# A change to a kernel

A Trainium2 kernel in Tile for eight cores. Each change is traced through the code before it is run; then its result is given, and at the end why.

## The inputs

From the reference program:

~~~python
kernel_name = 'mk_perceiver_d1_seqx_r2_7561ce'
~~~

The reference program's inputs, by name, type and shape, before any split over the cores:

~~~text
x: bfloat16 [2, 128, 512]
ctx_1024: bfloat16 [2, 2048, 512]
L0_xattn_Wq: bfloat16 [512, 512]
L0_xattn_bq: bfloat16 [512]
L0_xattn_Wk: bfloat16 [512, 512]
L0_xattn_bk: bfloat16 [512]
L0_xattn_Wv: bfloat16 [512, 512]
L0_xattn_bv: bfloat16 [512]
L0_xattn_Wo: bfloat16 [512, 512]
L0_xattn_bo: bfloat16 [512]
L0_attn_W_Q: bfloat16 [512, 512]
L0_attn_W_K: bfloat16 [512, 512]
L0_attn_W_V: bfloat16 [512, 512]
L0_ffn_W_r: bfloat16 [512, 512]
L0_ffn_W_k: bfloat16 [512, 512]
L0_ffn_W_v: bfloat16 [512, 512]
L0_ffn_mu_r: bfloat16 [512]
L0_ffn_mu_k: bfloat16 [512]
~~~

## The kernel

This version passes the check below.

~~~python
import numpy as np
import ml_dtypes
import concourse.bass as bass
import concourse.tile as tile
from concourse import mybir
ALU = mybir.AluOpType
ACT = mybir.ActivationFunctionType
AX = mybir.AxisListType
ET = mybir.EngineType
BF = mybir.dt.bfloat16
F32 = mybir.dt.float32
I32 = mybir.dt.int32
RG = [list(range(8))]
SCALE = float(1.0 / np.sqrt(32.0))
EPS = 1e-5
SAFE = 36.0
TW = ("L0_attn_W_Q", "L0_attn_W_K", "L0_attn_W_V", "L0_ffn_W_r", "L0_ffn_W_k", "L0_ffn_W_v")
VECS = ("L0_xattn_bq", "L0_xattn_bk", "L0_xattn_bv", "L0_xattn_bo", "L0_ffn_mu_r", "L0_ffn_mu_k")
def input_shard_spec():
    spec = {w: (("core_b", "hbm"), "core_a") for w in TW}
    spec["ctx_1024"] = ("core_a", ("core_b", "hbm"), None)
    return spec
def _const_tables():
    n = np.arange(128)
    ident = (n[:, None] == n[None, :]).astype(np.float32)
    b, j, p8 = n // 32, (n // 8) % 4, n % 8
    perm = (n[:, None] == (j * 32 + b * 8 + p8)[None, :]).astype(np.float32)
    negm = np.where(n[:, None] % 8 == n[None, :] % 8, 0.0, -30000.0).astype(np.float32)
    blk = (n[:, None] // 32 == np.arange(4)[None, :]).astype(np.float32)
    big = np.concatenate([ident, blk, perm, negm], axis=1).astype(ml_dtypes.bfloat16)
    hal = np.ones((8, 128, 1), np.float32)
    hal[0] = 0.0
    return big, hal
def kernel(tc, ins, outs):
    nc = tc.nc
    out = outs[0]
    big_np, hal_np = _const_tables()
    c_big = nc.inline_tensor(big_np, name="c_big")
    c_hal = nc.inline_tensor(hal_np, name="c_hal")
    with (
        tc.sbuf_pool(name="sb", bufs=1) as sb,
        tc.psum_pool(name="ps", bufs=1) as ps,
        tc.manual_schedule(),
    ):
        def two(tag, name):
            return ps.tile([128, 2, 512], F32, name=name, tag=tag)
        def one(tag, name, dt=F32):
            return ps.tile([128, 512] if dt == F32 else [128, 1024], dt, name=name, tag=tag)
        def tl(shape, name, dt=BF, **kw):
            return sb.tile(shape, dt, name=name, **kw)
        junk = tl([128, 512], "junk")
        nc.vector.memset(junk[:], 0.0)
        xall = tl([128, 2, 512], "xall")
        ctxT = tl([128, 4, 512], "ctxT")
        wq = tl([128, 4, 512], "wq")
        wk = tl([128, 4, 512], "wk")
        wv = tl([128, 4, 512], "wv")
        wo = tl([128, 4, 512], "wo")
        w6 = tl([128, 6, 2, 128], "w6")
        veca = tl([8, 128], "veca")
        vecb = tl([16, 128], "vecb")
        ib = tl([128, 132], "ib")
        pn = tl([128, 256], "pn")
        hal = tl([128, 1], "hal", F32)
        xo = tl([32, 512], "xo")
        def w4(name, lo, hi):
            return ins[name].rearrange("(k p) f -> p k f", p=128)[:, :, lo:hi]
        nc.scalar.dma_start_transpose(out=ctxT[:], in_=ins["ctx_1024"][0])
        nc.scalar.preload_act_table_set("natural_log_exp_and_others")
        nc.sync.dma_start(out=xall[:], in_=ins["x"].rearrange("b q f -> q b f"))
        nc.sync.dma_start(out=ib[:], in_=c_big[:, 0:132])
        nc.sync.dma_start(out=wk[:, :, 0:256], in_=w4("L0_xattn_Wk", 0, 256))
        nc.sync.dma_start(out=wq[:, :, 0:256], in_=w4("L0_xattn_Wq", 0, 256))
        def vec_load(i):
            dst = veca[4 * i : 4 * i + 4, :] if i < 2 else vecb[4 * i - 8 : 4 * i - 4, :]
            nc.gpsimd.dma_start(out=dst, in_=ins[VECS[i]].rearrange("(a f) -> a f", a=4))
        vec_load(0)
        vec_load(1)
        nc.gpsimd.dma_start(out=wk[:, :, 256:512], in_=w4("L0_xattn_Wk", 256, 512))
        nc.gpsimd.dma_start(out=wq[:, :, 256:512], in_=w4("L0_xattn_Wq", 256, 512))
        nc.gpsimd.dma_start(out=wv[:], in_=w4("L0_xattn_Wv", 0, 512))
        for i in range(2, 6):
            vec_load(i)
        for i, w in enumerate(TW):
            nc.sync.dma_start_transpose(out=w6[:, i], in_=ins[w][:, :])
        pid_sp = nc.sync.partition_id()
        nc.sync.dma_start(out=wo[:], in_=w4("L0_xattn_Wo", 0, 512))
        nc.sync.dma_start(out=pn[:], in_=c_big[:, 132:388])
        for a in range(2):
            nc.sync.dma_start(out=xo[16 * a : 16 * a + 16, :], in_=ins["x"][a, bass.ds(pid_sp * 16, 16), :])
        nc.sync.dma_start(out=hal[:], in_=c_hal[bass.ds(pid_sp, 1), :, :].rearrange("a p f -> p (a f)"))
        ident = ib[:, 0:128]
        blk = ib[:, 128:132]
        perm = pn[:, 0:128]
        negm = pn[:, 128:256]
        ones = tl([128, 128], "ones")
        onem = tl([128, 128], "onem")
        onec = tl([128, 1], "onec", F32)
        ism = tl([128, 32], "ism")
        nc.gpsimd.memset(ones[:], 1.0)
        nc.gpsimd.memset(onem[:], 1.0 / 512.0)
        nc.gpsimd.memset(onec[:], 1.0)
        epsc = tl([128, 1], "epsc", F32)
        nc.vector.memset(epsc[:], EPS)
        pid_v = nc.vector.partition_id()
        prev = (pid_v + 7) % 8
        av = pid_v // 4
        wt = tl([128, 8, 12, 128], "wt")
        rcv = tl([128, 8, 128], "rcv")
        hrc = tl([128, 8, 10], "hrc")
        fin = tl([64, 8, 256], "fin")
        with tc.collective(
            replica_groups=RG, shared_outs=[wt[:], rcv[:], hrc[:], fin[:]], sems=5
        ) as cc:
            s_w0, s_a, s_w1, s_h, s_f = cc.sems
            def wbcast(h):
                inc = cc.remote_dma_broadcast_einops(
                    wt[:, :, 6 * h : 6 * h + 6, :],
                    w6[:, 3 * h : 3 * h + 3].rearrange("p w k d -> p (w k) d"),
                    remote_sem=(s_w0, s_w1)[h],
                    repeat="R p w f -> S p R w f",
                )
                cc.wait_inc((s_w0, s_w1)[h], inc, acquire=[wt[:, :, 6 * h : 6 * h + 6, :]])
            t = one("B0", "warm")
            for i in range(10):
                nc.tensor.matmul(t[:], lhsT=junk[:, 0:128], rhs=junk[:], start=True, stop=True)
            xb = xall[:, bass.ds(av, 1), :].rearrange("p a f -> p (a f)")
            st = tl([128, 6], "st", F32)
            mv = tl([128, 2], "mv", F32)
            nc.vector.bn_stats(st[:], xb)
            nc.vector.bn_aggr(mv[:], st[:])
            lv = tl([128, 1], "lv", F32)
            rs = tl([128, 1], "rs", F32)
            nc.scalar.activation(lv[:], mv[:, 1:2], ACT.Ln, bias=epsc[:])
            nc.scalar.activation(rs[:], lv[:], ACT.Exp, scale=-0.5)
            xn = tl([128, 512], "xn")
            nc.vector.tensor_scalar(xn[:], xb, mv[:, 0:1], rs[:], ALU.subtract, ALU.mult)
            vcol = tl([128, 24], "vcol", F32)
            bqs = tl([128, 4], "bqs", F32)
            t = one("T", "pveca", BF)
            nc.tensor.transpose(t[:, 0:8], veca[:, :], ident[0:8, 0:8])
            nc.vector.tensor_copy(vcol[:, 0:8], t[:, 0:8])
            nc.vector.tensor_scalar(bqs[:], vcol[:, 0:4], SCALE, None, ALU.mult)
            bk, bo = vcol[:, 4:8], vcol[:, 12:16]
            kT = tl([128, 4, 512], "kT")
            qT = tl([128, 4, 128], "qT")
            qa = tl([128, 4, 128], "qa")
            xnT = tl([128, 4, 128], "xnT")
            kmx = tl([128, 4], "kmx", F32)
            kbl = tl([128, 4, 4], "kbl")
            viob = tl([128, 4], "viob")
            vjk = tl([128, 4, 4], "vjk")
            cnt = tl([128, 4], "cnt", F32)
            safe = tl([128, 4], "safe", F32)
            slot = [0]
            def nxt():
                slot[0] += 1
                return "B%d" % (slot[0] % 3)
            kt_ = {}
            qt_ = {}
            def kproj(m, lo=0, hi=4):
                if lo == 0:
                    kt_[m] = one(nxt(), "k%d" % m)
                for k in range(lo, hi):
                    nc.tensor.matmul(
                        kt_[m][:],
                        lhsT=wk[:, k, m * 128 : (m + 1) * 128],
                        rhs=ctxT[:, k, :],
                        start=(k == 0),
                        stop=(k == 3),
                    )
            def kevac(m):
                if m < 2:
                    nc.scalar.activation(kT[:, m], kt_[m][:], ACT.Identity, bias=bk[:, m : m + 1])
                else:
                    nc.vector.tensor_scalar(kT[:, m], kt_[m][:], bk[:, m : m + 1], None, ALU.add)
            def kmax(m):
                nc.vector.tensor_reduce(
                    kmx[:, m : m + 1], kT[:, m], axis=AX.X, op=ALU.max, apply_absolute_value=True
                )
            def kblk(m):
                nc.vector.tensor_scalar(kbl[:, m], blk, kmx[:, m : m + 1], None, ALU.mult)
            def qproj(m):
                qt_[m] = one(nxt(), "q%d" % m)
                for k in range(4):
                    nc.tensor.matmul(
                        qt_[m][:, 0:128],
                        lhsT=wq[:, k, m * 128 : (m + 1) * 128],
                        rhs=xnT[:, k, :],
                        start=(k == 0),
                        stop=(k == 3),
                    )
            def qevac(m):
                nc.vector.tensor_scalar(qT[:, m], qt_[m][:, 0:128], SCALE, bqs[:, m : m + 1], ALU.mult, ALU.add)
            def qabs(m):
                nc.vector.scalar_tensor_tensor(qa[:, m], qT[:, m], -1.0, qT[:, m], ALU.mult, ALU.max)
            tb = one("T", "bnd")
            def bound(g):
                nc.tensor.matmul(
                    tb[:, 16 * g : 16 * g + 4], lhsT=qa[:, g, :], rhs=kbl[:, g, :], start=True, stop=True
                )
            def viol(g):
                nc.vector.tensor_scalar(
                    vjk[:, g], tb[:, 16 * g : 16 * g + 4], SAFE, 0.0, ALU.is_gt, ALU.max, accum_out=viob[:, g : g + 1]
                )
            def gate(g):
                nc.tensor.matmul(
                    tb[:, 16 * g + 8 : 16 * g + 9], lhsT=ones[:], rhs=viob[:, g : g + 1], start=True, stop=True
                )
            def safeg(g):
                nc.vector.tensor_scalar(safe[:, g : g + 1], tb[:, 16 * g + 8 : 16 * g + 9], 0.5, None, ALU.is_lt)
            pts = [tl([128, 4, 4, 128], "pt%d" % g) for g in range(4)]
            def scores(g, i):
                t = two("P%d" % i, "st%d%d" % (g, i))
                for kt in range(4):
                    for j in (2 * i, 2 * i + 1):
                        nc.tensor.matmul(
                            t[:, j % 2, kt * 128 : (kt + 1) * 128],
                            lhsT=kT[32 * j : 32 * j + 32, g, kt * 128 : (kt + 1) * 128],
                            rhs=qT[32 * j : 32 * j + 32, g, :],
                            start=True,
                            stop=True,
                        )
                return t
            def expo(g, i, t):
                nc.scalar.activation(
                    pts[g][:, 2 * i : 2 * i + 2].rearrange("p j k q -> p j (k q)"),
                    t[:],
                    ACT.Exp,
                    scale=safe[:, g : g + 1],
                )
            v = tl([128, 4, 512], "v")
            def vproj(s):
                t = one(nxt(), "v%d" % s)
                for k in range(4):
                    nc.tensor.matmul(
                        t[:],
                        lhsT=ctxT[:, k, s * 128 : (s + 1) * 128],
                        rhs=wv[:, k, :],
                        start=(k == 0),
                        stop=(k == 3),
                    )
                nc.vector.tensor_copy(v[:, s], t[:])
            snd = tl([128, 8, 2, 4, 16], "snd")
            def pv(g):
                for z in range(2):
                    t = one(nxt(), "pv%d%d" % (g, z))
                    for kt in range(4):
                        for j in range(4):
                            nc.tensor.matmul(
                                t[32 * j : 32 * j + 32, 0:128],
                                lhsT=ones[:, 0:32] if z else v[:, kt, g * 128 + 32 * j : g * 128 + 32 * j + 32],
                                rhs=pts[g][:, j, kt, :],
                                start=(kt == 0),
                                stop=(kt == 3),
                            )
                    dst, src = snd[:, :, z, g, :], t[:, 0:128].rearrange("p (s q) -> p s q", s=8)
                    if g == 3 and z:
                        nc.scalar.copy(dst, src)
                    else:
                        nc.vector.tensor_copy(dst, src)
            t = one(nxt(), "pxt", BF)
            for k in range(4):
                nc.tensor.transpose(t[:, k * 128 : (k + 1) * 128], xn[:, k * 128 : (k + 1) * 128], ident)
            nc.scalar.copy(xnT[:].rearrange("p a b -> p (a b)"), t[:, 0:512])
            sc = {}
            kproj(0)
            kevac(0)
            qproj(0)
            qevac(0)
            kproj(1)
            kevac(1)
            kmax(0)
            qabs(0)
            kblk(0)
            sc[0] = scores(0, 0)
            sc[1] = scores(0, 1)
            qproj(1)
            qevac(1)
            bound(0)
            viol(0)
            qabs(1)
            kproj(2, 0, 2)
            gate(0)
            safeg(0)
            expo(0, 0, sc[0])
            expo(0, 1, sc[1])
            kmax(1)
            kblk(1)
            kproj(2, 2, 4)
            qproj(2)
            bound(1)
            viol(1)
            kevac(2)
            kproj(3, 0, 2)
            gate(1)
            safeg(1)
            kmax(2)
            qevac(2)
            qabs(2)
            kblk(2)
            kproj(3, 2, 4)
            sc[0] = scores(1, 0)
            expo(1, 0, sc[0])
            qproj(3)
            bound(2)
            viol(2)
            kevac(3)
            gate(2)
            safeg(2)
            sc[1] = scores(1, 1)
            expo(1, 1, sc[1])
            kmax(3)
            qevac(3)
            qabs(3)
            kblk(3)
            vproj(0)
            bound(3)
            viol(3)
            sc[0] = scores(2, 0)
            expo(2, 0, sc[0])
            gate(3)
            safeg(3)
            vproj(1)
            sc[1] = scores(2, 1)
            expo(2, 1, sc[1])
            t = one(nxt(), "pvecb", BF)
            nc.tensor.transpose(t[:, 0:16], vecb[:, :], ident[0:16, 0:16])
            nc.vector.tensor_copy(vcol[:, 8:24], t[:, 0:16])
            vproj(2)
            sc[0] = scores(3, 0)
            expo(3, 0, sc[0])
            vproj(3)
            sc[1] = scores(3, 1)
            expo(3, 1, sc[1])
            mur, muk = vcol[:, 16:20], vcol[:, 20:24]
            omr = tl([128, 4], "omr", F32)
            omk = tl([128, 4], "omk", F32)
            bvb = tl([128, 4], "bvb")
            hsnd = tl([128, 10], "hsnd")
            nc.vector.tensor_copy(bvb[:], vcol[:, 8:12])
            nc.vector.tensor_scalar(omk[:], muk, -1.0, 1.0, ALU.mult, ALU.add)
            nc.vector.tensor_scalar(omr[:], mur, -1.0, 1.0, ALU.mult, ALU.add)
            nc.vector.memset(hsnd[:, 9:10], 0.0)
            nc.vector.tensor_reduce(cnt[:, 0:1], safe[:], axis=AX.X, op=ALU.min)
            nc.vector.tensor_scalar(omk[:], omk[:], hal[:], None, ALU.mult)
            nc.vector.tensor_scalar(omr[:], omr[:], hal[:], None, ALU.mult)
            nc.vector.tensor_scalar(hsnd[:, 8:9], cnt[:, 0:1], 0.5, None, ALU.is_lt)
            for g in range(4):
                pv(g)
            wbcast(0)
            inc_a = cc.remote_dma_broadcast_einops(
                rcv[:],
                snd[:].rearrange("p s z g q -> p s (z g q)"),
                remote_sem=s_a,
                rearrange="R p S f -> S p R f",
            )
            cc.wait_inc(s_a, inc_a, acquire=[rcv[:]])
            wbcast(1)
            def wtl(w):
                return lambda k, m: wt[:, 4 * (k // 2) + m, 2 * w + k % 2, :]
            def mm44(dst, lhs, rhs, start, stop=True):
                for m in range(4):
                    for k in range(4):
                        nc.tensor.matmul(
                            dst[:, m * 32 : (m + 1) * 32],
                            lhsT=lhs(k, m),
                            rhs=rhs[:, k],
                            start=start and k == 0,
                            stop=stop and k == 3 and (start or m == 3),
                        )
            def woT(k, m):
                return wo[:, k, m * 128 : (m + 1) * 128]
            t = one("T", "pbv")
            for m in range(4):
                for k in range(4):
                    nc.tensor.matmul(
                        t[:, m : m + 1], lhsT=woT(k, m), rhs=bvb[:, k : k + 1], start=(k == 0), stop=(k == 3)
                    )
            bsum = tl([128, 4], "bsum", F32)
            nc.vector.tensor_tensor(bsum[:], t[:, 0:4], bo, ALU.add)
            t = one("B0", "pxo", BF)
            for k in range(4):
                nc.tensor.transpose(t[:, k * 32 : (k + 1) * 32], xo[:, k * 128 : (k + 1) * 128], ident[0:32, 0:32])
            xpb = tl([128, 4, 32], "xpb", F32)
            nc.vector.tensor_tensor(
                xpb[:],
                t[:, 0:128].rearrange("p (a b) -> p a b", a=4),
                bsum[:].unsqueeze(2).to_broadcast([128, 4, 32]),
                ALU.add,
            )
            xhi = tl([128, 128], "xhi")
            xlo = tl([128, 128], "xlo")
            xpf = xpb[:].rearrange("p a b -> p (a b)")
            nc.vector.tensor_copy(xhi[:], xpf)
            nc.vector.tensor_tensor(xlo[:], xpf, xhi[:], ALU.subtract)
            res_t = one("B1", "res")
            res = res_t[:, 0:128]
            nc.tensor.matmul(res, lhsT=ident, rhs=xhi[:], start=True, stop=False)
            nc.tensor.matmul(res, lhsT=ident, rhs=xlo[:], start=False, stop=False)
            res2_t = one("B2", "res2")
            res2 = res2_t[:, 0:128]
            nc.tensor.matmul(res2, lhsT=ident, rhs=xhi[:], start=True, stop=False)
            nc.tensor.matmul(res2, lhsT=ident, rhs=xlo[:], start=False, stop=False)
            def qkv(dst, lhs, cols):
                lo, hi = cols
                for k in range(4):
                    for j in range(4):
                        nc.tensor.matmul(
                            dst[32 * j : 32 * j + 32, lo * 128 : hi * 128],
                            lhsT=lhs(k),
                            rhs=wt[:, 4 * (k // 2) : 4 * (k // 2) + 4, :, 32 * j : 32 * j + 32].rearrange(
                                "p m (w kk) d -> p kk w m d", kk=2
                            )[:, k % 2, lo:hi],
                            start=(k == 0),
                            stop=(k == 3),
                        )
            wsum = tl([128, 384], "wsum", F32)
            t = two("P0", "pws")
            qkv(t[:, 0], lambda k: ones[:, 0:32], (0, 3))
            nc.scalar.copy(wsum[:], t[:, 0, 0:384])
            for j in range(4):
                nc.gpsimd.tensor_copy(ism[32 * j : 32 * j + 32, :], ident[32 * j : 32 * j + 32, 32 * j : 32 * j + 32])
            rv = rcv[:].rearrange("p (a i) f -> p a i f", a=2)
            z1 = tl([128, 2, 2, 64], "z1")
            nc.vector.tensor_tensor(z1[:], rv[:, :, 0:2, 64:128], rv[:, :, 2:4, 64:128], ALU.add)
            z2 = tl([128, 2, 64], "z2", F32)
            nc.vector.tensor_tensor(z2[:], z1[:, :, 0], z1[:, :, 1], ALU.add)
            lz = tl([128, 128], "lz", F32)
            rz = tl([128, 128], "rz", F32)
            nc.scalar.activation(lz[:], z2[:].rearrange("p a f -> p (a f)"), ACT.Ln)
            nc.scalar.activation(rz[:], lz[:], ACT.Exp, scale=-1.0)
            o1 = tl([128, 2, 2, 64], "o1")
            nc.vector.tensor_tensor(o1[:], rv[:, :, 0:2, 0:64], rv[:, :, 2:4, 0:64], ALU.add)
            o2 = tl([128, 2, 64], "o2", F32)
            nc.vector.tensor_tensor(o2[:], o1[:, :, 0], o1[:, :, 1], ALU.add)
            atb = tl([128, 4, 32], "atb")
            nc.vector.tensor_tensor(
                atb[:].rearrange("p g (a q) -> p a g q", a=2),
                o2[:].rearrange("p a (g q) -> p a g q", g=4),
                rz[:].rearrange("p (a g q) -> p a g q", a=2, g=4),
                ALU.mult,
            )
            mm44(res, woT, atb, False)
            x1b = tl([128, 4, 32], "x1b")
            nc.vector.tensor_copy(x1b[:].rearrange("p a b -> p (a b)"), res)
            tst = one("T", "pst")
            for c in (0, 1):
                for k in range(4):
                    for j in range(4):
                        nc.tensor.matmul(
                            tst[32 * j : 32 * j + 32, 0:1] if c == 0 else tst[32 * j : 32 * j + 32, 32:64],
                            lhsT=x1b[:, k, :],
                            rhs=onem[:, 0:1] if c == 0 else x1b[:, k, :],
                            start=(k == 0),
                            stop=(k == 3),
                        )
            xl = lambda k: x1b[:, k, :]
            tK = one("B0", "pK")
            tQ = two("P0", "pQ")
            tV = two("P1", "pV")
            qkv(tK, xl, (1, 2))
            qkv(tQ[:, 0], xl, (0, 1))
            qkv(tV[:, 0], xl, (2, 3))
            mm44(res2, woT, atb, False, False)
            nmean = tl([128, 1], "nmean", F32)
            nc.vector.tensor_scalar(nmean[:], tst[:, 0:1], -1.0, None, ALU.mult)
            gj = tl([128, 32], "gj", F32)
            esq = tl([128, 1], "esq", F32)
            nc.vector.scalar_tensor_tensor(
                gj[:], tst[:, 32:64], 1.0 / 512.0, ism[:], ALU.mult, ALU.mult, accum_out=esq[:]
            )
            var1 = tl([128, 1], "var1", F32)
            nc.vector.tensor_scalar(var1[:], tst[:, 0:1], nmean[:], esq[:], ALU.mult, ALU.add)
            lv1 = tl([128, 1], "lv1", F32)
            rs1 = tl([128, 1], "rs1", F32)
            nc.scalar.activation(lv1[:], var1[:], ACT.Ln, bias=epsc[:])
            nc.scalar.activation(rs1[:], lv1[:], ACT.Exp, scale=-0.5)
            kc = tl([128, 128], "kc", F32)
            krow = tl([128, 4, 32], "krow")
            nc.vector.scalar_tensor_tensor(
                kc[:], wsum[:, 128:256], nmean[:], tK[:, 128:256], ALU.mult, ALU.add
            )
            nc.vector.tensor_scalar(krow[:].rearrange("p a b -> p (a b)"), kc[:], rs1[:], None, ALU.mult)
            qc = tl([128, 4, 32], "qc", F32)
            nc.vector.scalar_tensor_tensor(
                qc[:].rearrange("p a b -> p (a b)"), wsum[:, 0:128], nmean[:], tQ[:, 0, 0:128], ALU.mult, ALU.add
            )
            qm = tl([128, 4], "qm", F32)
            nc.vector.tensor_reduce(qm[:], qc[:], axis=AX.X, op=ALU.max)
            qs = tl([128, 4, 32], "qs", F32)
            nc.vector.tensor_tensor(qs[:], qc[:], qm[:].unsqueeze(2).to_broadcast([128, 4, 32]), ALU.subtract)
            qe = tl([128, 4, 32], "qe", F32)
            nc.scalar.activation(qe[:], qs[:], ACT.Exp, scale=rs1[:])
            vrow = tl([128, 4, 32], "vrow")
            nc.vector.scalar_tensor_tensor(
                vrow[:].rearrange("p a b -> p (a b)"),
                wsum[:, 256:384],
                nmean[:],
                tV[:, 0, 256:384],
                ALU.mult,
                ALU.add,
            )
            tk = one("B0", "ptk")
            tvp = one("T", "ptv")
            for hq in range(4):
                for b in range(4):
                    nc.tensor.matmul(
                        tk[32 * b : 32 * b + 32, 32 * hq : 32 * hq + 32],
                        lhsT=krow[:, hq, :],
                        rhs=perm[:, 32 * b : 32 * b + 32],
                        start=True,
                        stop=True,
                    )
            tkv = tk[:, 0:128].rearrange("p (h q) -> p h q", q=8)
            km = tl([128, 8], "km", F32)
            nc.vector.tensor_reduce(km[:], tkv.rearrange("p h q -> p q h"), axis=AX.X, op=ALU.max)
            ks = tl([128, 16, 8], "ks", F32)
            nc.vector.tensor_tensor(ks[:], tkv, km[:].unsqueeze(1).to_broadcast([128, 16, 8]), ALU.subtract)
            ke = tl([128, 16, 8], "ke")
            nc.scalar.activation(ke[:], ks[:], ACT.Exp)
            qsum = tl([128, 4], "qsum", F32)
            nc.vector.tensor_reduce(qsum[:], qe[:], axis=AX.X, op=ALU.add)
            qr = tl([128, 4], "qr", F32)
            nc.vector.reciprocal(qr[:], qsum[:])
            qn = tl([128, 4, 32], "qn")
            nc.vector.scalar_tensor_tensor(
                qn[:], qe[:], rs1[:], qr[:].unsqueeze(2).to_broadcast([128, 4, 32]), ALU.mult, ALU.mult
            )
            for b in range(4):
                for hq in range(4):
                    nc.tensor.matmul(
                        tvp[32 * hq : 32 * hq + 32, 32 * b : 32 * b + 32],
                        lhsT=perm[:, 32 * b : 32 * b + 32],
                        rhs=vrow[:, hq, :],
                        start=True,
                        stop=True,
                    )
            vb = tl([128, 4, 32], "vb")
            nc.scalar.copy(vb[:].rearrange("p a b -> p (a b)"), tvp[:, 0:128])
            tq = one("B1", "ptq")
            for hq in range(4):
                for b in range(4):
                    nc.tensor.matmul(
                        tq[32 * b : 32 * b + 32, 32 * hq : 32 * hq + 32],
                        lhsT=qn[:, hq, :],
                        rhs=perm[:, 32 * b : 32 * b + 32],
                        start=True,
                        stop=True,
                    )
            ta = [two("P%d" % i, "pa%d" % i) for i in range(2)]
            for b in range(4):
                nc.tensor.matmul(ta[b // 2][:, b % 2, 0:128], lhsT=ident, rhs=negm, start=True, stop=False)
            ksum = tl([128, 8], "ksum", F32)
            nc.vector.tensor_reduce(ksum[:], ke[:].rearrange("p h q -> p q h"), axis=AX.X, op=ALU.add)
            kr = tl([128, 8], "kr", F32)
            nc.vector.reciprocal(kr[:], ksum[:])
            qb = tl([128, 16, 8], "qb")
            nc.vector.tensor_tensor(
                qb[:],
                tq[:, 0:128].rearrange("p (h q) -> p h q", q=8),
                kr[:].unsqueeze(1).to_broadcast([128, 16, 8]),
                ALU.mult,
            )
            kef = ke[:].rearrange("p h q -> p (h q)")
            qbf = qb[:].rearrange("p h q -> p (h q)")
            for b in range(4):
                nc.tensor.matmul(
                    ta[b // 2][:, b % 2, 0:128],
                    lhsT=kef[32 * b : 32 * b + 32, :],
                    rhs=qbf[32 * b : 32 * b + 32, :],
                    start=False,
                    stop=True,
                )
            am = tl([128, 4, 128], "am")
            nc.vector.tensor_scalar(am[:, 0:2], ta[0][:, :, 0:128], 0.0, None, ALU.max)
            nc.scalar.activation(am[:, 2:4], ta[1][:, :, 0:128], ACT.Relu)
            for b in range(4):
                for j in range(4):
                    nc.tensor.matmul(
                        res2[32 * j : 32 * j + 32, :].rearrange("p (h b q) -> p b h q", h=4, b=4)[:, b],
                        lhsT=vb[:, b, :],
                        rhs=am[:, b].rearrange("p (h j q) -> p j h q", h=4, j=4)[:, j],
                        start=False,
                        stop=(b == 3),
                    )
            x2b = tl([128, 4, 32], "x2b")
            sq2 = tl([128, 4, 32], "sq2")
            nc.vector.tensor_copy(x2b[:].rearrange("p a b -> p (a b)"), res2)
            nc.scalar.activation(sq2[:].rearrange("p a b -> p (a b)"), res2, ACT.Square)
            tl2 = one("B0", "pl2")
            for o, src in ((0, x2b), (1, sq2)):
                for k in range(4):
                    nc.tensor.matmul(
                        tl2[:, 32 * o : 32 * o + 32],
                        lhsT=onem[:],
                        rhs=src[:, k, :],
                        start=(k == 0),
                        stop=(k == 3),
                    )
            ty = one("B1", "pty")
            nc.tensor.matmul(ty[0:64, 0:256], lhsT=ident[:, 0:64], rhs=junk[:, 0:256], start=True, stop=False)
            x2p = tl([128, 2, 2, 16, 2], "x2p")
            nc.gpsimd.tensor_copy(
                x2p[:].rearrange("p l a q h -> p h l a q"),
                x2b[:].rearrange("p (h l) (a q) -> p h l a q", h=2, a=2),
            )
            def rows(src, stop):
                for l in range(2):
                    for a in range(2):
                        nc.tensor.matmul(
                            ty[32 * a : 32 * a + 32, l * 128 : l * 128 + 128],
                            lhsT=src[:, l, a].rearrange("p q h -> p (q h)"),
                            rhs=ident,
                            start=False,
                            stop=(stop and l == 1),
                        )
            msq = tl([128, 32], "msq", F32)
            nc.scalar.activation(msq[:], tl2[:, 0:32], ACT.Square)
            var2 = tl([128, 32], "var2", F32)
            nc.vector.tensor_tensor(var2[:], tl2[:, 32:64], msq[:], ALU.subtract)
            lv2 = tl([128, 32], "lv2", F32)
            rs2 = tl([128, 32], "rs2")
            nc.scalar.activation(lv2[:], var2[:], ACT.Ln, bias=epsc[:])
            nc.scalar.activation(rs2[:], lv2[:], ACT.Exp, scale=-0.5)
            xc = tl([128, 4, 32], "xc")
            nc.vector.tensor_tensor(
                xc[:], x2b[:], tl2[:, 0:32].unsqueeze(1).to_broadcast([128, 4, 32]), ALU.subtract
            )
            mixed = {}
            for nm_, mu in (("r", mur), ("k", muk)):
                a_ = tl([128, 4, 32], "a" + nm_)
                b_ = tl([128, 4, 32], "b" + nm_)
                nc.vector.tensor_tensor(a_[:], xc[:], mu.unsqueeze(2).to_broadcast([128, 4, 32]), ALU.mult)
                mixed[nm_] = (a_, b_)
            nc.vector.tensor_tensor(
                hsnd[:, 0:8].rearrange("p (k a) -> p k a", a=2),
                xc[:].rearrange("p k (a q) -> p k a q", a=2)[:, :, :, 15],
                rs2[:].rearrange("p (a q) -> p a q", a=2)[:, :, 15].unsqueeze(1).to_broadcast([128, 4, 2]),
                ALU.mult,
            )
            inc_h = cc.remote_dma_broadcast_einops(hrc[:], hsnd[:], remote_sem=s_h, repeat="R p f -> S p R f")
            cc.wait_inc(s_h, inc_h, acquire=[hrc[:]])
            rb = rs2[:].unsqueeze(1).to_broadcast([128, 4, 32])
            xa = {}
            xp = {}
            for nm_ in ("r", "k"):
                a_, b_ = mixed[nm_]
                xa[nm_] = tl([128, 4, 32], "xa" + nm_)
                nc.vector.tensor_tensor(xa[nm_][:], a_[:], rb, ALU.mult)
            xs = tl([128, 4, 32], "xs")
            nc.vector.tensor_tensor(xs[:], xc[:], rb, ALU.mult)
            for nm_ in ("r", "k"):
                xp[nm_] = tl([128, 4, 2, 16], "xp" + nm_)
                nc.vector.tensor_tensor(
                    xp[nm_][:, :, :, 1:16],
                    xs[:].rearrange("p k (a q) -> p k a q", a=2)[:, :, :, 0:15],
                    xa[nm_][:].rearrange("p k (a q) -> p k a q", a=2)[:, :, :, 0:15],
                    ALU.subtract,
                )
            tr = two("P0", "pfr")
            tkf = two("P1", "pfk")
            tf = {1: tr[:, 0], 0: tkf[:, 0]}
            for i in range(2):
                nc.tensor.matmul(tf[i][:, 0:128], lhsT=ident, rhs=junk[:, 0:128], start=True, stop=False)
            mm44(tf[1], wtl(3), xa["r"], False, False)
            mm44(tf[0], wtl(4), xa["k"], False, False)
            hv = hrc[:, bass.ds(prev, 1), 0:8].rearrange("p r (k a) -> p (r k) a", a=2)
            for nm_, om in (("r", omr), ("k", omk)):
                nc.vector.tensor_tensor(
                    xp[nm_][:, :, :, 0], hv, om[:].unsqueeze(2).to_broadcast([128, 4, 2]), ALU.mult
                )
            def mm44b(dst, w, src):
                for m in range(4):
                    for k in range(4):
                        nc.tensor.matmul(
                            dst[:, m * 32 : (m + 1) * 32],
                            lhsT=wtl(w)(k, m),
                            rhs=src[:, k].rearrange("p a q -> p (a q)"),
                            start=False,
                            stop=(k == 3 and m == 3),
                        )
            mm44b(tf[1], 3, xp["r"])
            mm44b(tf[0], 4, xp["k"])
            eh = tl([128, 128], "eh", F32)
            nc.vector.tensor_scalar(eh[:], tf[1][:, 0:128], -43.0, None, ALU.max)
            krl = tl([128, 128], "krl")
            nc.scalar.activation(krl[:], tf[0][:, 0:128], ACT.Relu)
            ka = tl([128, 4, 32], "ka")
            nc.vector.tensor_tensor(ka[:].rearrange("p a b -> p (a b)"), krl[:], krl[:], ALU.mult)
            e1 = tl([128, 128], "e1", F32)
            e2 = tl([128, 128], "e2", F32)
            rg = tl([128, 128], "rg", F32)
            nc.scalar.activation(e1[:], eh[:], ACT.Exp, scale=-1.0)
            nc.scalar.activation(e2[:], e1[:], ACT.Ln, bias=onec[:])
            nc.scalar.activation(rg[:], e2[:], ACT.Exp, scale=-1.0)
            tv = one("T", "pfv")
            mm44(tv, wtl(5), ka, True)
            rows(x2p, False)
            yb = tl([128, 2, 2, 16, 2], "yb")
            nc.vector.tensor_tensor(
                yb[:].rearrange("p l a q h -> p h l a q"),
                tv[:, 0:128].rearrange("p (h l a q) -> p h l a q", h=2, l=2, a=2),
                rg[:].rearrange("p (h l a q) -> p h l a q", h=2, l=2, a=2),
                ALU.mult,
            )
            rows(yb, True)
            yo = tl([64, 256], "yo")
            nc.vector.tensor_copy(yo[:], ty[0:64, 0:256])
            inc_f = cc.remote_dma_broadcast_einops(fin[:], yo[:], remote_sem=s_f, repeat="R p f -> S p R f")
            cc.wait_inc(s_f, inc_f, acquire=[fin[:]])
        for a in range(2):
            (nc.sync, nc.scalar)[a].dma_start(
                out=out[a].rearrange("(r q) (h f) -> (q h) r f", q=16, h=2),
                in_=fin[32 * a : 32 * a + 32],
            )
~~~

## The check

Each version is built for the chip and then run in the instruction-level simulator with its race detector on. The run must end, and the outputs must be finite and agree with the reference within bounds. A version can fail by a data race, a semaphore race, a deadlock, NaN or inf, wrong values, a read of memory that it has not written, or a refusal by the build. The simulator fills memory that was never written with NaN and refuses most reads of bytes that still belong to an earlier tile. Tile gives a tile its slot at its first write; tiles of one tag take their slots in the order in which the code first writes them, while other ready work may be reordered; a deadlock over slots is found when the kernel is built.

## Change 1, to the kernel above

~~~diff
--- before.py
+++ after.py
@@ -193,6 +193,9 @@
             def qevac(m):
                 nc.vector.tensor_scalar(qT[:, m], qt_[m][:, 0:128], SCALE, bqs[:, m : m + 1], ALU.mult, ALU.add)
             def qabs(m):
+                if m < 2:
+                    nc.scalar.activation(qa[:, m], qT[:, m], ACT.Abs)
+                    return
                 nc.vector.scalar_tensor_tensor(qa[:, m], qT[:, m], -1.0, qT[:, m], ALU.mult, ALU.max)
             tb = one("T", "bnd")
             def bound(g):
@@ -230,109 +233,122 @@
                     scale=safe[:, g : g + 1],
                 )
             v = tl([128, 4, 512], "v")
-            def vproj(s):
-                t = one(nxt(), "v%d" % s)
-                for k in range(4):
-                    nc.tensor.matmul(
-                        t[:],
+            vt_ = {}
+            def vproj(s, lo=0, hi=4):
+                if lo == 0:
+                    vt_[s] = one(nxt(), "v%d" % s)
+                for k in range(lo, hi):
+                    nc.tensor.matmul(
+                        vt_[s][:],
                         lhsT=ctxT[:, k, s * 128 : (s + 1) * 128],
                         rhs=wv[:, k, :],
                         start=(k == 0),
                         stop=(k == 3),
                     )
-                nc.vector.tensor_copy(v[:, s], t[:])
+            def vevac(s):
+                nc.vector.tensor_copy(v[:, s], vt_[s][:])
             snd = tl([128, 8, 2, 4, 16], "snd")
-            def pv(g):
-                for z in range(2):
-                    t = one(nxt(), "pv%d%d" % (g, z))
-                    for kt in range(4):
-                        for j in range(4):
-                            nc.tensor.matmul(
-                                t[32 * j : 32 * j + 32, 0:128],
-                                lhsT=ones[:, 0:32] if z else v[:, kt, g * 128 + 32 * j : g * 128 + 32 * j + 32],
-                                rhs=pts[g][:, j, kt, :],
-                                start=(kt == 0),
-                                stop=(kt == 3),
-                            )
-                    dst, src = snd[:, :, z, g, :], t[:, 0:128].rearrange("p (s q) -> p s q", s=8)
-                    if g == 3 and z:
-                        nc.scalar.copy(dst, src)
-                    else:
-                        nc.vector.tensor_copy(dst, src)
+            def pv(g, z, eng):
+                t = one(nxt(), "pv%d%d" % (g, z))
+                for kt in range(4):
+                    for j in range(4):
+                        nc.tensor.matmul(
+                            t[32 * j : 32 * j + 32, 0:128],
+                            lhsT=ones[:, 0:32] if z else v[:, kt, g * 128 + 32 * j : g * 128 + 32 * j + 32],
+                            rhs=pts[g][:, j, kt, :],
+                            start=(kt == 0),
+                            stop=(kt == 3),
+                        )
+                dst, src = snd[:, :, z, g, :], t[:, 0:128].rearrange("p (s q) -> p s q", s=8)
+                if eng == "a":
+                    nc.scalar.copy(dst, src)
+                else:
+                    nc.vector.tensor_copy(dst, src)
             t = one(nxt(), "pxt", BF)
             for k in range(4):
                 nc.tensor.transpose(t[:, k * 128 : (k + 1) * 128], xn[:, k * 128 : (k + 1) * 128], ident)
             nc.scalar.copy(xnT[:].rearrange("p a b -> p (a b)"), t[:, 0:512])
             sc = {}
+            def sc_exp(g, i):
+                expo(g, i, scores(g, i))
             kproj(0)
             kevac(0)
             qproj(0)
             qevac(0)
+            qabs(0)
             kproj(1)
             kevac(1)
             kmax(0)
-            qabs(0)
+            qproj(1)
+            qevac(1)
+            qabs(1)
             kblk(0)
             sc[0] = scores(0, 0)
             sc[1] = scores(0, 1)
-            qproj(1)
-            qevac(1)
             bound(0)
             viol(0)
-            qabs(1)
             kproj(2, 0, 2)
             gate(0)
             safeg(0)
             expo(0, 0, sc[0])
             expo(0, 1, sc[1])
+            kproj(2, 2, 4)
             kmax(1)
             kblk(1)
-            kproj(2, 2, 4)
             qproj(2)
+            kproj(3, 0, 2)
             bound(1)
+            kevac(2)
             viol(1)
-            kevac(2)
-            kproj(3, 0, 2)
+            qevac(2)
+            kproj(3, 2, 4)
+            sc_exp(1, 0)
             gate(1)
             safeg(1)
+            qproj(3)
             kmax(2)
-            qevac(2)
             qabs(2)
             kblk(2)
-            kproj(3, 2, 4)
-            sc[0] = scores(1, 0)
-            expo(1, 0, sc[0])
-            qproj(3)
+            sc_exp(1, 1)
+            vproj(0, 0, 2)
             bound(2)
+            kevac(3)
             viol(2)
-            kevac(3)
+            qevac(3)
+            vproj(0, 2, 4)
+            sc_exp(2, 0)
             gate(2)
             safeg(2)
-            sc[1] = scores(1, 1)
-            expo(1, 1, sc[1])
             kmax(3)
-            qevac(3)
             qabs(3)
             kblk(3)
-            vproj(0)
+            vproj(1, 0, 2)
+            sc_exp(2, 1)
+            vproj(1, 2, 4)
             bound(3)
+            vevac(0)
             viol(3)
-            sc[0] = scores(2, 0)
-            expo(2, 0, sc[0])
+            vproj(2, 0, 2)
+            sc_exp(3, 0)
             gate(3)
             safeg(3)
-            vproj(1)
-            sc[1] = scores(2, 1)
-            expo(2, 1, sc[1])
-            t = one(nxt(), "pvecb", BF)
+            vevac(1)
+            vproj(2, 2, 4)
+            vevac(2)
+            sc_exp(3, 1)
+            vproj(3)
+            vevac(3)
+            pv(0, 1, "v")
+            pv(1, 1, "v")
+            pv(2, 1, "v")
+            pv(0, 0, "v")
+            pv(1, 0, "v")
+            pv(2, 0, "v")
+            pv(3, 1, "a")
+            pv(3, 0, "v")
+            t = one("T", "pvecb", BF)
             nc.tensor.transpose(t[:, 0:16], vecb[:, :], ident[0:16, 0:16])
             nc.vector.tensor_copy(vcol[:, 8:24], t[:, 0:16])
-            vproj(2)
-            sc[0] = scores(3, 0)
-            expo(3, 0, sc[0])
-            vproj(3)
-            sc[1] = scores(3, 1)
-            expo(3, 1, sc[1])
             mur, muk = vcol[:, 16:20], vcol[:, 20:24]
             omr = tl([128, 4], "omr", F32)
             omk = tl([128, 4], "omk", F32)
@@ -346,8 +362,6 @@
             nc.vector.tensor_scalar(omk[:], omk[:], hal[:], None, ALU.mult)
             nc.vector.tensor_scalar(omr[:], omr[:], hal[:], None, ALU.mult)
             nc.vector.tensor_scalar(hsnd[:, 8:9], cnt[:, 0:1], 0.5, None, ALU.is_lt)
-            for g in range(4):
-                pv(g)
             wbcast(0)
             inc_a = cc.remote_dma_broadcast_einops(
                 rcv[:],
@@ -371,37 +385,6 @@
                         )
             def woT(k, m):
                 return wo[:, k, m * 128 : (m + 1) * 128]
-            t = one("T", "pbv")
-            for m in range(4):
-                for k in range(4):
-                    nc.tensor.matmul(
-                        t[:, m : m + 1], lhsT=woT(k, m), rhs=bvb[:, k : k + 1], start=(k == 0), stop=(k == 3)
-                    )
-            bsum = tl([128, 4], "bsum", F32)
-            nc.vector.tensor_tensor(bsum[:], t[:, 0:4], bo, ALU.add)
-            t = one("B0", "pxo", BF)
-            for k in range(4):
-                nc.tensor.transpose(t[:, k * 32 : (k + 1) * 32], xo[:, k * 128 : (k + 1) * 128], ident[0:32, 0:32])
-            xpb = tl([128, 4, 32], "xpb", F32)
-            nc.vector.tensor_tensor(
-                xpb[:],
-                t[:, 0:128].rearrange("p (a b) -> p a b", a=4),
-                bsum[:].unsqueeze(2).to_broadcast([128, 4, 32]),
-                ALU.add,
-            )
-            xhi = tl([128, 128], "xhi")
-            xlo = tl([128, 128], "xlo")
-            xpf = xpb[:].rearrange("p a b -> p (a b)")
-            nc.vector.tensor_copy(xhi[:], xpf)
-            nc.vector.tensor_tensor(xlo[:], xpf, xhi[:], ALU.subtract)
-            res_t = one("B1", "res")
-            res = res_t[:, 0:128]
-            nc.tensor.matmul(res, lhsT=ident, rhs=xhi[:], start=True, stop=False)
-            nc.tensor.matmul(res, lhsT=ident, rhs=xlo[:], start=False, stop=False)
-            res2_t = one("B2", "res2")
-            res2 = res2_t[:, 0:128]
-            nc.tensor.matmul(res2, lhsT=ident, rhs=xhi[:], start=True, stop=False)
-            nc.tensor.matmul(res2, lhsT=ident, rhs=xlo[:], start=False, stop=False)
             def qkv(dst, lhs, cols):
                 lo, hi = cols
                 for k in range(4):
@@ -419,6 +402,37 @@
             t = two("P0", "pws")
             qkv(t[:, 0], lambda k: ones[:, 0:32], (0, 3))
             nc.scalar.copy(wsum[:], t[:, 0, 0:384])
+            t = one("T", "pbv")
+            for m in range(4):
+                for k in range(4):
+                    nc.tensor.matmul(
+                        t[:, m : m + 1], lhsT=woT(k, m), rhs=bvb[:, k : k + 1], start=(k == 0), stop=(k == 3)
+                    )
+            bsum = tl([128, 4], "bsum", F32)
+            nc.vector.tensor_tensor(bsum[:], t[:, 0:4], bo, ALU.add)
+            t = one("B0", "pxo", BF)
+            for k in range(4):
+                nc.tensor.transpose(t[:, k * 32 : (k + 1) * 32], xo[:, k * 128 : (k + 1) * 128], ident[0:32, 0:32])
+            xpb = tl([128, 4, 32], "xpb", F32)
+            nc.vector.tensor_tensor(
+                xpb[:],
+                t[:, 0:128].rearrange("p (a b) -> p a b", a=4),
+                bsum[:].unsqueeze(2).to_broadcast([128, 4, 32]),
+                ALU.add,
+            )
+            xhi = tl([128, 128], "xhi")
+            xlo = tl([128, 128], "xlo")
+            xpf = xpb[:].rearrange("p a b -> p (a b)")
+            nc.vector.tensor_copy(xhi[:], xpf)
+            nc.vector.tensor_tensor(xlo[:], xpf, xhi[:], ALU.subtract)
+            res_t = one("B1", "res")
+            res = res_t[:, 0:128]
+            nc.tensor.matmul(res, lhsT=ident, rhs=xhi[:], start=True, stop=False)
+            nc.tensor.matmul(res, lhsT=ident, rhs=xlo[:], start=False, stop=False)
+            res2_t = one("B2", "res2")
+            res2 = res2_t[:, 0:128]
+            nc.tensor.matmul(res2, lhsT=ident, rhs=xhi[:], start=True, stop=False)
+            nc.tensor.matmul(res2, lhsT=ident, rhs=xlo[:], start=False, stop=False)
             for j in range(4):
                 nc.gpsimd.tensor_copy(ism[32 * j : 32 * j + 32, :], ident[32 * j : 32 * j + 32, 32 * j : 32 * j + 32])
             rv = rcv[:].rearrange("p (a i) f -> p a i f", a=2)
@@ -462,7 +476,6 @@
             qkv(tK, xl, (1, 2))
             qkv(tQ[:, 0], xl, (0, 1))
             qkv(tV[:, 0], xl, (2, 3))
-            mm44(res2, woT, atb, False, False)
             nmean = tl([128, 1], "nmean", F32)
             nc.vector.tensor_scalar(nmean[:], tst[:, 0:1], -1.0, None, ALU.mult)
             gj = tl([128, 32], "gj", F32)
@@ -512,6 +525,7 @@
                         start=True,
                         stop=True,
                     )
+            mm44(res2, woT, atb, False, False)
             tkv = tk[:, 0:128].rearrange("p (h q) -> p h q", q=8)
             km = tl([128, 8], "km", F32)
             nc.vector.tensor_reduce(km[:], tkv.rearrange("p h q -> p q h"), axis=AX.X, op=ALU.max)
~~~

### Trace

1. The diff, hunk by hunk.
 - `qabs(m)`: for m < 2 it becomes a ScalarE `ACT.Abs` from `qT[:, m]` to `qa[:, m]`.
 - `vproj` is split by `lo, hi`, with its tile in `vt_`, and the copy moves to `vevac(s)`.
 - `pv(g, z, eng)` emits one half per call.
 - A new `sc_exp(g, i)` calls `scores` then `expo`.
 - The emission order of `kproj`, `qproj`, `bound`, `viol`, `gate`, `safeg`, scores, `vproj` and `pv` changes. This affects tags B0 to B2, P0, P1, T and the columns of `safe`.
 - `pvecb` moves from a `nxt()` tag to T, after all `pv` calls.
 - `pws` now precedes `pbv`, `pxo`, `res` and `res2`.
 - `mm44(res2, ...)` moves after the `ptk` matmuls.

2. `qabs` on ScalarE. `qT` and `qa` are bf16 SBUF tiles, and ScalarE may read and write SBUF. `qabs(0)` follows `qevac(0)`, and `qabs(1)` follows `qevac(1)`, so `qT[:, 0]` and `qT[:, 1]` are written first. The Trainium skill's ScalarE page lists abs among the cheap functions present in every table set, so the preloaded set serves it. Values equal max(-q, q). No fault here.

3. Slots of `nxt()`. By hand: pxt B1, k0 B2, q0 B0, k1 B1, q1 B2, k2 B0, q2 B1, k3 B2, q3 B0, v0 B1, v1 B2, v2 B0, v3 B1. Then pv01 B2, pv11 B0, pv21 B1, pv00 B2, pv10 B0, pv20 B1, pv31 B2, pv30 B0. Could a new tile be first written before the old one's last reader appears?
 - q3 takes B0 after `kevac(2)`.
 - v0 takes B1 after `qevac(2)`.
 - v1 takes B2 after `kevac(3)`.
 - v2 takes B0 after `qevac(3)`.
 - v3 takes B1 after `vevac(0)`.
 - pv01 takes B2 after `vevac(1)`, pv11 takes B0 after `vevac(2)`, and pv21 takes B1 after `vevac(3)`.
 Each previous reader precedes the new first write, so no slot cycle arises.

4. Split accumulations. `vproj(0, 0, 2)` opens a group in B1. `bound(2)` and `viol(2)` touch only T before `vproj(0, 2, 4)` continues with `start=(k == 0)` false. `vproj(2, 0, 2)` is in B0 while `sc_exp(3, 0)` writes P0 and `gate(3)` writes T. `kproj(3, 0, 2)` in B2 has only T in between. No other matmul clears those banks between the halves.

5. `pvecb` in T. The earlier T tile `tb` has its last read in `safeg(3)`, before the new transpose. The later `pbv` follows the copy `vcol[:, 8:24]`. Readers `mur`, `muk`, `bvb` and `bo` come after that copy. Ordered.

6. Score tiles P0 and P1. `scores(0, 0)` and `scores(0, 1)` are read by `expo(0, 0, sc[0])` and `expo(0, 1, sc[1])` before `sc_exp(1, 0)` takes P0. Every later `sc_exp` reads its tile at once. Operands: `kT[:, 2]` and `qT[:, 2]` come from `kevac(2)` and `qevac(2)` before `sc_exp(2, 0)`; group 3 likewise. The PSUM operand is sound.

7. The other operand of `expo` is `scale=safe[:, g : g + 1]`. Who writes that column before the first read? `safe = tl([128, 4], "safe", F32)` has no memset in the printed code. Its only writer is `safeg(g)`, one column per call: `nc.vector.tensor_scalar(safe[:, g : g + 1], tb[...], 0.5, None, ALU.is_lt)`.
 - First trip, g = 0: `gate(0)`, `safeg(0)`, then `expo(0, 0, sc[0])`. Column 0 is written before its read, and the tile gets its slot here.
 - Second trip, g = 1: the new text reads `kproj(3, 2, 4)`, `sc_exp(1, 0)`, `gate(1)`, `safeg(1)`. `sc_exp(1, 0)` emits `expo(1, 0, ...)`, which reads `safe[:, 1:2]`. Only column 0 has been written by then.

8. Could dependency tracking make that Exp wait for `safeg(1)`? The dependencies are drawn from accesses as they are traced. At the moment `expo(1, 0)` is traced, the later write does not exist, so the relation recorded is write-after-read: `safeg(1)` must follow the Exp. The order is therefore fixed in the wrong direction. In the old text `safeg(1)` preceded both `scores(1, 0)` and its `expo`, so the move removed the read-after-write edge.

9. The later trips repeat it. `sc_exp(2, 0)` stands before `gate(2)` and `safeg(2)`, reading column 2 unwritten. `sc_exp(3, 0)` stands before `gate(3)` and `safeg(3)`, reading column 3 unwritten. The second halves, `sc_exp(1, 1)`, `sc_exp(2, 1)` and `sc_exp(3, 1)`, follow their `safeg` and read written columns.

10. What the read gives. `safe` is its own SBUF tile in a pool with bufs 1, and its columns 1 to 3 are never-written bytes at those points. The simulator has them as NaN. The Exp with `func(scale * in + bias)` would then take NaN as its scale. The unwritten read itself comes first.

11. Tail hunks. `pws` takes P0 after `expo(3, 0)`. It needs `wt` from both `wbcast` calls, already issued above it, and these send `w6`, which does not depend on `pbv`. Moving `pbv`, `pxo` and `res` behind it makes no cycle. `pxo` takes B0 after pv30's copy, `res` takes B1 after pv20's copy, and `res2` takes B2 after pv31's ScalarE copy.

12. The moved `mm44(res2, woT, atb, False, False)` still follows `res2`'s opening `start=True` matmul in B2. It precedes the `start=False` matmuls with `vb` and the read into `x2b`. In between, `ptk` writes B0, so the group's bits in B2 stay. Sums are unchanged.

13. Weighing. Slots, banks, split groups, `pvecb` and the tail reorder all hold. The one fault is the three early `sc_exp(g, 0)` calls for g = 1, 2, 3. It is certain on every schedule, because the traced order places the read of `safe[:, g]` before its only write. First met is `expo(1, 0)` reading `safe[:, 1:2]`, never written. The forecast is a failure as a read of unwritten memory.

Verdict before the run: it reads memory that it has not written, or goes out of bounds (chance of passing: 3 in 100).

### Result

The version read memory that it had not written, or went out of bounds.

~~~text
concourse.bass_interp.WorkerFailure: Worker process crashed during simulation: 1 (exit code 1), 2 (exit code 1), 3 (exit code 1), 4 (exit code 1), 5 (exit code 1), 6 (exit code 1), 7 (exit code 1), 8 (exit code 1)
Worker 1 raised RuntimeError: Attempt to read data for sbuf tensor safe_199 (id: 45) accessed memory that's uninitialized
(The other workers' errors are in this exception's `raised`, and on stderr.)
~~~

## Trying a fix

Steps 7 to 9 found it: the tensor `safe_199` in Worker 1's message is the tile `safe`, whose columns 1 to 3 are read by `expo(g, 0)` before `safeg(g)`. Each of the three needs its `expo` after `safeg(g)`; `scores(g, 0)` may stay early.

~~~diff
--- before.py
+++ after.py
@@ -303,7 +303,8 @@
             qevac(2)
             kproj(3, 2, 4)
-            sc_exp(1, 0)
+            sc[0] = scores(1, 0)
             gate(1)
             safeg(1)
+            expo(1, 0, sc[0])
             qproj(3)
             kmax(2)
@@ -317,7 +318,8 @@
             qevac(3)
             vproj(0, 2, 4)
-            sc_exp(2, 0)
+            sc[0] = scores(2, 0)
             gate(2)
             safeg(2)
+            expo(2, 0, sc[0])
             kmax(3)
             qabs(3)
@@ -330,7 +332,8 @@
             viol(3)
             vproj(2, 0, 2)
-            sc_exp(3, 0)
+            sc[0] = scores(3, 0)
             gate(3)
             safeg(3)
+            expo(3, 0, sc[0])
             vevac(1)
             vproj(2, 2, 4)
~~~

Each `expo(g, 0)` now follows the only write of its `safe` column, so the read-after-write edge exists. Between `scores(g, 0)` and its `expo` stand only a matmul into T and its VectorE read, and the next P0 tile is first written after that `expo`, so no slot cycle appears. The remaining risk is a fault further on, in the reordered `pv` calls or the moved tail, which the first failure hid; none shows in the code. Chance of passing: 91 in 100.

The patched version passed the check.

The run confirms that the three moved `expo(g, 0, sc[0])` calls cure the fault and that no second fault was hidden behind it; the patched version was not run on a chip. The early `scores(g, 0)` stay, so the only thing given up is the fused call at three places, where each Exp now waits for its `safeg(g)`. The three hunks ran together, so none is proven alone. No other printed call needs the same mend.

## Why change 1 failed

The deciding rule is that most reads of a tile, such as this Exp's read of its scale, need a write of those bytes traced before them: Tile draws a dependency from accesses in the traced order, so a later write is only held behind the read. The first half comes from the check's statement. Before the change, every `safeg(g)` stood ahead of both Exps of its group.

A chip would meet the same fault (not run). ACTIVATE computes `func(scale * in + bias)`, as the Trainium skill's ScalarE page states, and the scale would be whatever bytes SBUF held.

The trace in hindsight. The forecast before the first run was right. Step 7 decided it by asking who writes `safe[:, 1:2]` before the first read, and step 8 showed why tracking cannot reverse the order.

Step 4 is false at "has only T in between": between the halves of `kproj(3)`, `kevac(2)` reads B0 and `qevac(2)` reads B1. No matmul enters B2, so its conclusion stands.

Step 11 is false at "needs `wt` from both `wbcast` calls": `qkv(..., (0, 3))` reads w 0 to 2, entries 0 to 5 of 12, which `wbcast(0)` alone fills.

The patched version keeps the slot order, split groups, T reuse and moved tail, so those doubts are settled for this check.

To carry over. When a helper fuses a producer with its consumer, as `sc_exp` fuses `scores` and `expo`, check for every call that each other operand of the consumer, here the `safe` column, is already written in the traced order.
